# Layer 2 (multi-head attention): semaphore waits thinned and re-based across the gather, fill, projection, softmax and scan stages

A Trainium2 kernel in raw Bass, reviewed for correctness before it was run.

## The reference

~~~python
import numpy as np
import jax
import jax.numpy as jnp
def _softmax(x, axis=-1):
    return jax.nn.softmax(x, axis=axis)
def _gelu(x):
    return jax.nn.gelu(x, approximate=True)
def _silu(x):
    return jax.nn.silu(x)
def _sigmoid(x):
    return jax.nn.sigmoid(x)
def _layernorm(x, axis=-1, eps=1e-05):
    m = jnp.mean(x, axis=axis, keepdims=True)
    v = jnp.var(x, axis=axis, keepdims=True)
    return (x - m) / jnp.sqrt(v + eps)
def _scatter_add(tgt, idx, src, axis=0):
    return tgt.at[idx].add(src)
def _segment_sum(src, seg, n):
    return jax.ops.segment_sum(src, seg, n)
kernel_name = 'mk_gnn_resnorm_d4_gnn_r16_d47cf1'
def setup_inputs(seed: int=0):
    np.random.seed(seed)
    _w = jnp.asarray
    def _rec_inputs():
        import jax
        import jax.numpy as jnp
        _gk = jax.random.key(seed)
        x = -0.000202 + 1 * jax.random.normal(jax.random.fold_in(_gk, 1), (6250, 64), jnp.float32)
        _s = jax.random.randint(jax.random.fold_in(_gk, 2), (50000,), 0, 6250, jnp.int32)
        _d = jax.random.randint(jax.random.fold_in(_gk, 3), (50000,), 0, 6250, jnp.int32)
        _loop = jnp.arange(6250, dtype=jnp.int32)
        src = jnp.concatenate([_s, _d, _loop])
        dst = jnp.concatenate([_d, _s, _loop])
        _o = jnp.argsort(dst, stable=True)
        src = src[_o]
        dst = dst[_o]
        edge_type_16 = jax.random.randint(jax.random.fold_in(_gk, 13), (106250,), 0, 16, jnp.int32)
        edge_type_8 = jax.random.randint(jax.random.fold_in(_gk, 14), (106250,), 0, 8, jnp.int32)
        return (x, src, dst, edge_type_16, edge_type_8)
    x, src, dst, edge_type_16, edge_type_8 = _rec_inputs()
    def _L0_gnn_setup():
        import jax, jax.numpy as jnp
        import numpy as np
        N_NODES = 6250
        N_EDGES = 62500
        D_IN = 64
        D_OUT = 64
        N_RELS = 16
        key = jax.random.key(seed)
        k1, k2, k3, k4, k5 = jax.random.split(key, 5)
        feat = jax.random.normal(k1, (N_NODES, D_IN), dtype=jnp.float32)
        weight = jax.random.normal(k2, (N_RELS, D_IN, D_OUT), dtype=jnp.float32) * 0.05
        src = jax.random.randint(k3, (N_EDGES,), 0, N_NODES)
        dst = jax.random.randint(k4, (N_EDGES,), 0, N_NODES)
        etypes = jax.random.randint(k5, (N_EDGES,), 0, N_RELS)
        return {'feat': feat, 'weight': weight, 'src': src, 'dst': dst, 'etypes': etypes}
    _L0_gnn_all = _L0_gnn_setup()
    _L0_gnn_in = {k: v for k, v in _L0_gnn_all.items() if k in ('weight',)}
    del _L0_gnn_all
    def _L1_gnn_setup():
        import jax, jax.numpy as jnp
        import numpy as np
        N_NODES = 3125
        N_EDGES = 50000
        FEAT_DIM = 64
        key = jax.random.key(seed)
        k1, k2, k3 = jax.random.split(key, 3)
        x = jax.random.normal(k1, (N_NODES, FEAT_DIM), dtype=jnp.float32)
        beta = jnp.ones((1,), dtype=jnp.float32)
        row_index = jnp.sort(jax.random.randint(k2, (N_EDGES,), 0, N_NODES, dtype=jnp.int32))
        col_index = jax.random.randint(k3, (N_EDGES,), 0, N_NODES, dtype=jnp.int32)
        return {'x': x, 'beta': beta, 'row_index': row_index, 'col_index': col_index}
    _L1_gnn_all = _L1_gnn_setup()
    _L1_gnn_in = {k: v for k, v in _L1_gnn_all.items() if k in ('beta',)}
    del _L1_gnn_all
    def _L2_gnn_setup():
        import jax, jax.numpy as jnp
        import numpy as np
        N = 3125
        E = 50000
        H = 6
        F_IN = 64
        F_OUT = 64
        NEG_SLOPE = 0.2
        key = jax.random.key(seed)
        k1, k2, k3, k4, k5 = jax.random.split(key, 5)
        x = jax.random.normal(k1, (N, F_IN), jnp.float32)
        edge_idx = jax.random.randint(k2, (2, E), 0, N, dtype=jnp.int64)
        scale = 1.0 / np.sqrt(F_IN)
        W_l = jax.random.normal(k3, (F_IN, H * F_OUT), jnp.float32) * scale
        W_r = jax.random.normal(k4, (F_IN, H * F_OUT), jnp.float32) * scale
        att = jax.random.normal(k5, (H, F_OUT), jnp.float32) * scale
        bias = jnp.zeros((F_OUT,), jnp.float32)
        return {'x': x, 'edge_idx': edge_idx, 'W_l': W_l, 'W_r': W_r, 'att': att, 'bias': bias}
    _L2_gnn_all = _L2_gnn_setup()
    _L2_gnn_in = {k: v for k, v in _L2_gnn_all.items() if k in ('W_l', 'W_r', 'att', 'bias')}
    del _L2_gnn_all
    def _L3_gnn_setup():
        import jax, jax.numpy as jnp
        import numpy as np
        N_NODES = 6250
        N_EDGES = 100000
        IN_FEAT = 64
        OUT_FEAT = 64
        NUM_RELS = 8
        NUM_BASES = 2
        key = jax.random.key(seed)
        k_feat, k_w, k_c, k_lw, k_src, k_dst, k_et = jax.random.split(key, 7)
        feat = jax.random.normal(k_feat, (N_NODES, IN_FEAT), dtype=jnp.float32)
        bound = 1.0 / np.sqrt(IN_FEAT)
        W = jax.random.uniform(k_w, (NUM_BASES, IN_FEAT, OUT_FEAT), dtype=jnp.float32, minval=-bound, maxval=bound)
        coeff = jax.random.normal(k_c, (NUM_RELS, NUM_BASES), dtype=jnp.float32)
        h_bias = jnp.zeros((OUT_FEAT,), dtype=jnp.float32)
        loop_weight = jax.random.normal(k_lw, (IN_FEAT, OUT_FEAT), dtype=jnp.float32) * (1.0 / np.sqrt(IN_FEAT))
        src = jax.random.randint(k_src, (N_EDGES,), 0, N_NODES, dtype=jnp.int32)
        dst = jax.random.randint(k_dst, (N_EDGES,), 0, N_NODES, dtype=jnp.int32)
        etypes = jax.random.randint(k_et, (N_EDGES,), 0, NUM_RELS, dtype=jnp.int32)
        return {'feat': feat, 'W': W, 'coeff': coeff, 'h_bias': h_bias, 'loop_weight': loop_weight, 'src': src, 'dst': dst, 'etypes': etypes}
    _L3_gnn_all = _L3_gnn_setup()
    _L3_gnn_in = {k: v for k, v in _L3_gnn_all.items() if k in ('W', 'coeff', 'h_bias', 'loop_weight')}
    del _L3_gnn_all
    return {'x': x, 'src': src, 'dst': dst, 'edge_type_16': edge_type_16, 'edge_type_8': edge_type_8, 'L0_gnn_weight': _L0_gnn_in['weight'], 'L1_gnn_beta': _L1_gnn_in['beta'], 'L2_gnn_W_l': _L2_gnn_in['W_l'], 'L2_gnn_W_r': _L2_gnn_in['W_r'], 'L2_gnn_att': _L2_gnn_in['att'], 'L2_gnn_bias': _L2_gnn_in['bias'], 'L3_gnn_W': _L3_gnn_in['W'], 'L3_gnn_coeff': _L3_gnn_in['coeff'], 'L3_gnn_h_bias': _L3_gnn_in['h_bias'], 'L3_gnn_loop_weight': _L3_gnn_in['loop_weight']}
def reference(x, src, dst, edge_type_16, edge_type_8, L0_gnn_weight, L1_gnn_beta, L2_gnn_W_l, L2_gnn_W_r, L2_gnn_att, L2_gnn_bias, L3_gnn_W, L3_gnn_coeff, L3_gnn_h_bias, L3_gnn_loop_weight):
    import jax
    import jax.numpy as jnp
    def _L0_gnn_ref(feat, weight, src, dst, etypes):
        import jax, jax.numpy as jnp
        import numpy as np
        N_NODES = 6250
        N_EDGES = 62500
        D_IN = 64
        D_OUT = 64
        N_RELS = 16
        h = feat[src]
        n_rels = weight.shape[0]
        e, d_out = (h.shape[0], weight.shape[2])
        def step(m, rw):
            r, w_r = rw
            mask = jnp.where(etypes == r, 1.0, 0.0).astype(h.dtype)
            m = m + mask[:, None] * (h @ w_r)
            return (m, None)
        m0 = jnp.zeros((e, d_out), dtype=h.dtype)
        m, _ = jax.lax.scan(step, m0, (jnp.arange(n_rels), weight))
        out = jax.ops.segment_sum(m, dst, num_segments=feat.shape[0])
        return out
    def _L1_gnn_ref(x, beta, row_index, col_index):
        import jax, jax.numpy as jnp
        import numpy as np
        N_NODES = 3125
        N_EDGES = 50000
        FEAT_DIM = 64
        N = x.shape[0]
        eps = 1e-08
        xn = x * jax.lax.rsqrt(jnp.sum(x * x, axis=-1, keepdims=True) + eps)
        att = beta[0] * jnp.sum(xn[row_index] * xn[col_index], axis=-1)
        m = jax.ops.segment_max(att, row_index, num_segments=N)
        m = jnp.where(jnp.isfinite(m), m, 0.0)
        e = jnp.exp(att - m[row_index])
        denom = jax.ops.segment_sum(e, row_index, num_segments=N)
        alpha = e / jnp.maximum(denom[row_index], 1e-16)
        out = jax.ops.segment_sum(alpha[:, None] * x[col_index], row_index, num_segments=N)
        return out
    def _L2_gnn_ref(x, edge_idx, W_l, W_r, att, bias):
        import jax, jax.numpy as jnp
        import numpy as np
        N = 3125
        E = 50000
        H = 6
        F_IN = 64
        F_OUT = 64
        NEG_SLOPE = 0.2
        n = x.shape[0]
        loops = jnp.arange(n, dtype=edge_idx.dtype)
        src = jnp.concatenate([edge_idx[0], loops])
        dst = jnp.concatenate([edge_idx[1], loops])
        gl = (x @ W_l).reshape(n, H, F_OUT)
        gr = (x @ W_r).reshape(n, H, F_OUT)
        s = jax.nn.leaky_relu(gl[src] + gr[dst], NEG_SLOPE)
        e = jnp.einsum('ehf,hf->eh', s, att)
        m = jax.ops.segment_max(e, dst, num_segments=n)
        p = jnp.exp(e - m[dst])
        denom = jax.ops.segment_sum(p, dst, num_segments=n)
        alpha = p / (denom[dst] + 1e-16)
        msg = alpha[:, :, None] * gl[src]
        out = jax.ops.segment_sum(msg, dst, num_segments=n)
        out = out.mean(axis=1) + bias
        return jax.nn.selu(out)
    def _L3_gnn_ref(feat, W, coeff, h_bias, loop_weight, src, dst, etypes):
        import jax, jax.numpy as jnp
        import numpy as np
        N_NODES = 6250
        N_EDGES = 100000
        IN_FEAT = 64
        OUT_FEAT = 64
        NUM_RELS = 8
        NUM_BASES = 2
        n_nodes, in_feat = feat.shape
        num_bases = coeff.shape[1]
        out_feat = W.shape[-1]
        msg = coeff[etypes][:, :, None] * feat[src][:, None, :]
        agg = jax.ops.segment_sum(msg, dst, num_segments=n_nodes)
        h = agg.reshape(n_nodes, num_bases * in_feat) @ W.reshape(num_bases * in_feat, out_feat)
        h = h + h_bias
        h = h + feat @ loop_weight
        return h
    edge_index = jnp.stack([src, dst])
    x = _layernorm(x + _L0_gnn_ref(x, L0_gnn_weight, src, dst, edge_type_16), axis=-1)
    x = _layernorm(x + _L1_gnn_ref(x, L1_gnn_beta, src, dst), axis=-1)
    x = _layernorm(x + _L2_gnn_ref(x, edge_index, L2_gnn_W_l, L2_gnn_W_r, L2_gnn_att, L2_gnn_bias), axis=-1)
    x = _layernorm(x + _L3_gnn_ref(x, L3_gnn_W, L3_gnn_coeff, L3_gnn_h_bias, L3_gnn_loop_weight, src, dst, edge_type_8), axis=-1)
    return x
_drawn_inputs = setup_inputs
def setup_inputs(seed=0):
    import zlib
    import numpy as np
    out = dict(_drawn_inputs(seed))
    spreads = {'L2_gnn_bias': (0.0, 0.1), 'L3_gnn_h_bias': (0.0, 0.295)}
    factors = {}
    for name, (base, spread) in spreads.items():
        noise = np.random.default_rng([zlib.crc32(name.encode()), seed]).standard_normal(out[name].shape)
        drawn = base * np.exp(spread * noise) if base else spread * noise
        out[name] = jnp.asarray(drawn.astype(out[name].dtype))
    for name, factor in factors.items():
        out[name] = (out[name] * factor).astype(out[name].dtype)
    return out
~~~

## The kernel before

This version passed the check below.

Parts that the change does not touch are left out, as marked.

~~~python
import math
from contextlib import ExitStack
import concourse.bass as bass
from concourse import mybir
P = 128
D = 64
N = 6250
NL = 49
NN = P * NL
E = 106250
NC = 832
EP = P * NC
CH = 16
NCH = NC // CH
R0 = 16
R3 = 8
NBS = 2
H = 6
HW = H * 65
RW = HW + H
R1 = 65 + D
BIG = 1e30
SKIP = 200000.0
GN = 7
NG = NL // GN
NB = (NN + 511) // 512
HV = 4
NX = 6
N1 = 5
NGR = CH // 4
FR = 5
N0 = 8
RA = 4
LAM, ALP = 1.0507009873554805, 1.6732632423543772
HF = ((1999, 8), (1361, 9), (1733, 7), (1117, 10), (1871, 6), (1553, 9))
TWINS = [(a_, b_) for a_ in range(len(HF)) for b_ in range(a_)]
NPR = len(TWINS)
# ... lines 38 to 49 left out
def gathered_before(L, b):
    late = sum(16 * CH // 2 for n in (N0, N1)[0:L] if b == (NCH - 1) % n)
    return sum(16 * CH // h * len(range(b // h, NCH, n)) for n, h in ((N0, 1), (N1, 1), (NX, 2), (4, 1))[0:L] if b // h < n) - late
def stored_before(L, b):
    late = sum(m for l, (m, n) in enumerate(((16, N0), (16, 3), (48, 2))[0:L]) if b == (NCH - 1) % n)
    return sum(16 * len(range(b, NCH, n)) for n in (N0, 3, 2, 3)[0:L] if b < n) + late
# ... lines 56 to 59 left out
def build(nc, x, src, dst, et16, et8, w0, beta, wl, wr, att, bias2, w3, coeff, hbias, loopw, out):
# ... lines 61 to 63 left out
    ALU = mybir.AluOpType
    ACT = mybir.ActivationFunctionType
    AX = mybir.AxisListType.X
    def dram(name, shape, dt=F32):
        return nc.dram_tensor(name, shape, dt).ap()
# ... lines 69 to 79 left out
    with ExitStack() as ctx:
# ... lines 81 to 89 left out
        names += ["gx", "cx", "st", "sc", "co", "cf"]
        names += [f"g_{i}" for i in range(2 * NX)] + [f"s_{i}" for i in range(N0)]
        names += [f"ys{i}" for i in range(4)] + [f"nod_{i}" for i in range(2)]
        S = {n: ctx.enter_context(nc.semaphore("k_" + n)) for n in names}
        def sb(name, shape, dt=F32):
            return ctx.enter_context(nc.sbuf_tensor(name, shape, dt))
# ... lines 96 to 101 left out
        X = sb("X", [P, NL, D])
        R = sb("R", [P, NL, D])
# ... lines 104 to 108 left out
        KH = sb("KH", [P, P])
        LOH = sb("LOH", [P, NL])
# ... lines 111 to 123 left out
        WB = sb("WB", [P, D])
        LW = sb("LW", [P, 2, D])
        WLR = sb("WLR", [P, H * D])
        WS = sb("WS", [D, H * D])
# ... lines 128 to 141 left out
        ARENA = 38400
        AR = sb("AR", [P, ARENA])
# ... lines 144 to 154 left out
        PS = [ctx.enter_context(nc.psum_tensor(f"ps{i}", [P, 512], F32)) for i in range(8)]
        def load(e, o, i, sem):
            e.dma_start(o, i, allow_slow_non_contiguous=True).then_inc(S[sem], 16)
        def gather(o, table, idx, sem):
            g.indirect_dma_start(out=o, out_offset=None, in_=table,
                                 in_offset=bass.IndirectOffsetOnAxis(ap=idx, axis=0)).then_inc(S[sem], 16)
        def scatter(table, i, idx, sem):
            g.indirect_dma_start(out=table, out_offset=bass.IndirectOffsetOnAxis(ap=idx, axis=0), in_=i, in_offset=None,
                                 bounds_check=EP - 1, oob_is_err=False).then_inc(S[sem], 16)
        def chunk_view(st, c):
# ... lines 165 to 171 left out
        AF = AR[:, 0:NC * 2].bitcast(I32)
# ... lines 173 to 182 left out
        dlo = arena(4000, NC).bitcast(I32)
        pf, cont, key, df_, eqn, inv, pos, eqc = (sm[:, k:k + 1] for k in range(3, 11))
        dg = arena(6000, 2, P)
        ohh = arena(17400, CH * 98 // 2).bitcast(BF16).rearrange("p (j a) -> p j a", j=CH)
# ... lines 187 to 193 left out
        HS = arena(20000, len(HF), NC).bitcast(I32)
        HD = arena(20000 + len(HF) * NC, len(HF), NC).bitcast(I32)
# ... lines 196 to 199 left out
        IO = arena(5000, NN).bitcast(I32)
        CN = arena(5000 + NN, NN)
        JJ = arena(5000 + 2 * NN, NN)
        RR = arena(5000 + 3 * NN, NC, 4).bitcast(I32)
# ... lines 204 to 271 left out
        def masks_v(e, c, k):
            e.wait_ge(S["pl"], 5)
            c.then(lambda: v.tensor_copy(pf, pidx))
            c.up(v.tensor_copy(df_, Df[:, 0:1]))
            c.up(v.tensor_tensor(eqn, Df[:, NC - 1:NC], dnf, ALU.is_equal))
            c.then(lambda: v.tensor_scalar(inv, pf, 126.5, None, op0=ALU.is_lt))
            c.then(lambda: v.tensor_tensor(cont, eqn, inv, ALU.mult))
            c.then(lambda: v.tensor_scalar(key, Df[:, NC - 1:NC], 1.0, None, op0=ALU.add))
# ... lines 280 to 291 left out
            c.then(lambda: v.reduce_sum(eqc, scr, AX))
            c.then(lambda: v.tensor_scalar(pos, pf, float(NC), -1.0, op0=ALU.mult, op1=ALU.add))
            c.then(lambda: v.tensor_tensor(pos, pos, eqc, ALU.add))
            c.then(lambda: v.tensor_copy(fixg[:], pos))
# ... lines 296 to 329 left out
        def carries_v(e, c):
            c.hold()
            v.tensor_scalar(ramps, ident[:], pf, None, op0=ALU.mult).then_inc(S["tl"], 1)
            e.wait_ge(S["pmd"], 1)
            c.then(lambda: v.tensor_scalar(upto, PS[1][:, 2 * P:3 * P], float(NL), key, op0=ALU.mult, op1=ALU.is_le))
# ... lines 335 to 400 left out
        NBUF = 4
        GB = arena(13200, NBUF, CH * D)
# ... lines 403 to 422 left out
        def gates0_a(e, i):
            c, j0, n = UN0[i]
            e.wait_ge(S["init"], 13)
            if n == CH and i >= 2:
                e.wait_ge(S["sc"], scans_upto(UN0, D, i - 1))
# ... lines 428 to 456 left out
        def linear_chunk_g(e, tab, idx, c):
            b = c % N0
            buf = ring0(c)
            if c >= N0:
                e.wait_ge(S[f"s_{b}"], 16 * (c // N0))
                if c - N0 + 1 < FR:
                    e.wait_ge(S["lin0"], lin_at(c - N0 + 1, 0))
                elif c - N0 + 1 == FR:
                    e.wait_ge(S["st"], 1)
            for j in range(CH):
# ... lines 467 to 474 left out
        def linear_chunk_v(e, c):
            buf, prev = ring0(c), ring0(c - 1)
            e.wait_ge(S["rc"], 24 * (c + 1))
            for j in range(CH):
                if c == 0 and j == 0:
                    continue
                if c or j > 1:
                    e.wait_ge(S["lin0"], lin_at(c, j) - 1)
                v.scalar_tensor_tensor(out=buf[:, j, :], in0=buf[:, j - 1, :] if j else prev[:, CH - 1, :],
                                       scalar=gf[:, c * CH + j:c * CH + j + 1], in1=buf[:, j, :],
                                       op0=ALU.mult, op1=ALU.add).then_inc(S["lin0"], 1)
        def linear_chunk_y(e, st, c):
            if c < FR:
                e.wait_ge(S["lin0"], lin_at(c, CH - 1))
                load(e, columns_view(st, c * CH, CH), ring0(c).rearrange("p j d -> p (j d)"), f"s_{c % N0}")
            for i, (cu, j0, n) in enumerate(UN0):
                if cu == c:
                    e.wait_ge(S["co"], i + 1)
                    load(e, columns_view(st, c * CH + j0, n), ring0(c)[:, j0:j0 + n, :].rearrange("p j d -> p (j d)"),
                         f"s_{c % N0}")
        Tl0 = t0v(len(UN0) - 1)[:, :, CH // 2 - 1]
        Z0 = arena(20000, 2, CH * RA * D)
        zT0 = arena(28192, 2, 1024)
        WAB = arena(30300, 2, RA * D)
# ... lines 499 to 502 left out
        YB = ((4, 5), (6, 1))
# ... lines 504 to 571 left out
        def stored_all(e, L, n):
            more = (16, 16, 48, 16)[L]
            for b in range(n):
                e.wait_ge(S[f"s_{b}"], stored_before(L, b) + 16 * len(range(b, NCH, n)) + (more if b == (NCH - 1) % n else 0))
        def node_gathers(L, q, NBt, st):
            nb = NBt[:, q % 2, :].rearrange("p (l d) -> p l d", l=GN)
# ... lines 578 to 690 left out
        def gates1_a(e, c):
            if c >= 3:
                e.wait_ge(S["sc"], raised("sc", 1) + 3 * (c - 2))
            else:
                e.wait_ge(S["init"], 16)
            gates_a(gx1(c), c * CH, CH).then_inc(S["gx"], 1)
        def summed1_a(e, c):
            e.wait_ge(S["sc"], raised("sc", 1) + 3 * (c + 1))
            if c >= 3:
                e.wait_ge(S[f"s_{c % 3}"], stored_before(1, c % 3) + 16 * (c // 3))
            n = CH // 2 if c == NCH - 1 else CH
            Sv = S1[:, c % 3, :].rearrange("p (j d) -> p j d", j=CH)
# ... lines 703 to 746 left out
        def soft1(e, c, i):
# ... lines 748 to 758 left out
            if i <= 1:
                m = v.tensor_tensor(TM1[:, :, 32 * i:32 * i + 32], Gv[:, :, 32 * i:32 * i + 32],
                                    xf1(c, i).rearrange("p d j -> p j d"), ALU.mult)
            elif i == 2:
                m = v.reduce_sum(e1, TM1, AX)
            elif i == 3:
                m = v.tensor_tensor(e1, e1, Gv[:, :, D], ALU.mult)
            elif i == 4:
                m = v.tensor_tensor_scan(mf1, Bn[:, c * CH:(c + 1) * CH], e1, Sp[:, CH - 1, 65:66] if c else -BIG,
                                         ALU.add, ALU.max)
            elif i == 5:
                m = v.tensor_tensor_scan(m1[:, ::-1], Bn[:, c * CH + 1:(c + 1) * CH + 1][:, ::-1], mf1[:, ::-1],
                                         -BIG, ALU.add, ALU.max)
            elif i == 6:
                m = v.tensor_tensor(pe_[:, 0:CH], e1, m1, ALU.subtract)
            elif i == 7:
                m = v.scalar_tensor_tensor(out=pe_[:, CH:CH + 1], in0=Sp[:, CH - 1, 65:66], scalar=Bn[:, c * CH:c * CH + 1],
                                           in1=m1[:, 0:1], op0=ALU.add, op1=ALU.subtract)
            else:
                if c >= 3:
                    e.wait_ge(S[f"s_{c % 3}"], stored_before(1, c % 3) + 16 * (c // 3))
                m = v.tensor_copy(Sv[:, :, 65], m1)
            m.then_inc(S["q1"], 1)
# ... lines 782 to 815 left out
        KE = arena(15400, P)
        LOE = arena(15600, NL)
# ... lines 818 to 823 left out
        def ends_v(e, c):
            c.hold()
            v.tensor_scalar(ramp1, ident[:], pf, None, op0=ALU.mult).then_inc(S["el"], 1)
            c.then(lambda: v.tensor_tensor(ke, df_, inv, ALU.subtract))
            e.wait_ge(S["ep"], 1)
# ... lines 829 to 853 left out
        def layer1_v(e):
            for bank in (5, 6, 7):
                v.memset(PS[bank][:], 0.0).then_inc(S["init"], 1)
            ends_v(e, vc)
            for i in range(4):
# ... lines 859 to 902 left out
        def layer1_y(e):
            for c in range(NCH):
                e.wait_ge(S["q1"], q1_at(c + 1))
                n = CH // 2 if c == NCH - 1 else CH
                for j in range(0, CH, n):
                    e.wait_ge(S["co"], raised("co", 1) + c + 1 + j // n)
                    load(e, columns_view(s1, c * CH + j, n), S1[:, c % 3, j * 66:(j + n) * 66], f"s_{c % 3}")
        def mend_tiles(heads, base):
            aw = heads * 65
# ... lines 912 to 919 left out
        def mend_max_v(e, c, L, Tl, heads, base, i):
# ... lines 921 to 931 left out
            if i < nb:
                k_ = min(3, heads - 3 * i)
                c.then(lambda: v.tensor_tensor(mk[:, 3 * i:3 * i + k_, :], PS[i][:, 0:k_ * P].rearrange("p (a b) -> p a b", b=P),
                                               bc(msk[:].unsqueeze(1), [P, k_, P]), ALU.add))
            elif i == nb:
                c.then(lambda: v.tensor_reduce(res, mk, AX, ALU.max))
            else:
                c.hold()
                v.tensor_tensor(mseg, ml, mseg, ALU.subtract).then_inc(S["mv"], 1)
        def mend_soft_v(e, c, L, Tl, heads, base):
            aw = heads * 65
            fr, dgm, mk, Ts, mseg, mc, Mx, w1, w2 = mend_tiles(heads, base)
            e.wait_ge(*((S["co"], raised("co", 2)) if L == 1 else (S["t2"], NC - 1)))
            e.wait_ge(S["ma"], 3 * L - 2)
            Tv = Tl[:, 0:aw].rearrange("p (h d) -> p h d", h=heads)
# ... lines 947 to 992 left out
        WP = arena(30000, 2, 3 * P)
        VP = arena(30800, 2, 32)
# ... lines 995 to 1041 left out
        def own_e_t(e, u):
# ... lines 1043 to 1053 left out
            if u:
                e.wait_ge(S["or"], u)
            for i in range(n):
                m = t.transpose(PS[7][:, i * P:(i + 1) * P], eto[:, u % 2, i * P:(i + 1) * P], ident[:])
            m.then_inc(S["of"], 1)
        def own_e_a(e, u):
            w_ = (4 - u % 2) * P
            e.wait_ge(S["oe"], u + 1)
            if u >= 2:
                e.wait_ge(S["of"], u - 1)
            s.copy(eto[:, u % 2, 0:w_], PS[6][:, 0:w_]).then_inc(S["ofo"], 1)
        def own_r_v(e, u):
            q, hf = divmod(u, 2)
            n = 4 - hf
            view = PS[7][:, 0:n * P].rearrange("p (i t x) -> p i x t", i=n, t=4)[:, :, 0:H, :]
            cols = slice(q * GN + hf, q * GN + hf + 2 * n - 1, 2)
            e.wait_ge(S["of"], u + 1)
            v.reduce_sum(es[:, cols, :], view, AX).then_inc(S["or"], 1)
        XS = arena(0, NX, CH * P)
        xi2 = arena(12300, P)
        S2 = arena(13312, 2, CH * RW)
        XT2 = arena(25984, 6, 512)
        RL2 = arena(29056, 5, 3 * 512)
        eb = arena(36736, H, CH)
        mf2 = arena(36832, H, CH)
        mb2 = arena(36928, H, CH)
        Bb = arena(37024, H * CH + 1)
        Bf = Bb[:, 0:H * CH].rearrange("p (h j) -> p h j", h=H)
        pf2 = arena(37216, 2, H * (CH + 1))
        pw2 = PS[5][:, 0:H * (CH + 1)]
        tmp2 = PS[5][:, 112:112 + HW].rearrange("p (h d) -> p h d", h=H)
        ETs = arena(37810, 512)
        logits = PS[7][:].rearrange("p (i q x) -> p x q i", i=4, q=4)[:, 0:H]
        B2 = 4 * CH * P
        T2 = S2[:, (NCH - 1) % 2, :].rearrange("p (j d) -> p j d", j=CH)[:, CH - 1, :]
        def xsv(c):
            return XS[:, c % NX, :].rearrange("p (j d) -> p j d", j=CH)
        def s2v(c):
            return S2[:, c % 2, :].rearrange("p (j d) -> p j d", j=CH)
        def p2v(c):
            return pf2[:, c % 2, 0:H * CH].rearrange("p (h j) -> p h j", h=H)
        def q2_at(c):
            return 6 * c - 2 if c else 0
        def p2_end(c):
            return 9 * c + 8
        def g2_chunk(e, c, general):
            for j in range(CH):
                if c >= NX and j % 2 == 0:
                    e.wait_ge(S["p2"], p2_end(c - NX) - 7 + j // 2)
                    e.wait_ge(S["ap"], 33 * (c - NX) + 1 + 2 * (j + 2))
                sem = f"g_{2 * (c % NX) + j // 8}"
                gather(xsv(c)[:, j, :], xt2, Si[:, c * CH + j:c * CH + j + 1], "to" if general else sem)
            if general:
                e.wait_ge(S["to"], 16 * CH * (NCH + c + 1))
                for j in range(CH):
                    gather(xsv(c)[:, j, D:P], xd, Dd[:, c * CH + j:c * CH + j + 1], f"g_{2 * (c % NX) + j // 8}")
        def fill2(e, c, j):
            cur, prv = xsv(c), xsv(c - 1)
            if j % 8 == 0:
                k = 2 * (c % NX) + j // 8
                e.wait_ge(S[f"g_{k}"], gathered_before(2, k) + 8 * CH * (c // NX + 1))
            if c == 0 and j == 0:
                e.wait_ge(S["xdi"], 32)
                v.tensor_copy(cur[:, 0, D:P], xi2[:, 0:D]).then_inc(S["f2"], 1)
                return
            e.wait_ge(S["f2"], 16 * c + j)
            v.copy_predicated(cur[:, j, D:P], bc(gi[:, c * CH + j:c * CH + j + 1], [P, D]),
                              cur[:, j - 1, D:P] if j else prv[:, CH - 1, D:P]).then_inc(S["f2"], 1)
        def pt_t(e, u):
            c, q = divmod(u, NGR)
            if q % 2 == 0:
                e.wait_ge(S["f2"], 16 * c + 4 * q + 8)
            if u >= 2:
                e.wait_ge(S["at"], u - 1)
            for i in range(4):
                m = t.transpose(PS[u % 2][:, i * P:(i + 1) * P], xsv(c)[:, 4 * q + i, :], ident[:])
            m.then_inc(S["pt"], 1)
        def pt_a(e, u):
            e.wait_ge(S["pt"], u + 1)
            if u >= 6:
                e.wait_ge(S["pe"], (u - 6) // NGR + 1)
            s.copy(XT2[:, u % 6, :], PS[u % 2][:]).then_inc(S["at"], 1)
        def pm_t(e, u, ch):
            k = 3 * u + ch
            if ch == 0:
                e.wait_ge(S["at"], u + 1)
            if k >= 3:
                e.wait_ge(S["ar"], k - 2)
            t.matmul(PS[2 + k % 3][:], WLR[:, ch * P:(ch + 1) * P], XT2[:, u % 6, :], start=True, stop=True).then_inc(S["pm"], 1)
        def pm_a(e, u, ch):
            k = 3 * u + ch
            e.wait_ge(S["pm"], k + 1)
            if ch == 0 and u >= 5:
                e.wait_ge(S["pe"], (u - 5) // NGR + 1)
            s.activation(RL2[:, u % 5, ch * 512:(ch + 1) * 512], PS[2 + k % 3][:], ACT.Relu).then_inc(S["ar"], 1)
        def pe_t(e, c, ch):
            if ch == 0 and c:
                e.wait_ge(S["ae"], c)
            for q in range(NGR):
                u = c * NGR + q
                e.wait_ge(S["ar"], 3 * u + 3)
                w_, m_ = (A8[:, ch, :], RL2[:, u % 5, ch * 512:(ch + 1) * 512]) if ch < 3 else (Vm[:], XT2[:, u % 6, :])
                m = t.matmul(PS[6][32 * q:32 * q + 32, :], w_, m_, start=(ch == 0), stop=(ch == 3))
            if ch == 3:
                m.then_inc(S["pe"], 1)
        def pe_a(e, c):
            e.wait_ge(S["pe"], c + 1)
            if c:
                e.wait_ge(S["pf"], c)
            s.copy(ETs, PS[6][:]).then_inc(S["ae"], 1)
        def pf_t(e, c):
            e.wait_ge(S["ae"], c + 1)
            if c:
                e.wait_ge(S["q2"], q2_at(c - 1) + (5 if c > 1 else 4))
            for i in range(4):
                m = t.transpose(PS[7][:, i * P:(i + 1) * P], ETs[:, i * P:(i + 1) * P], ident[:])
            m.then_inc(S["pf"], 1)
        def pf_a(e, c):
            e.wait_ge(S["pf"], c + 1)
            s.copy(eb.rearrange("p h (q i) -> p h q i", q=4), logits).then_inc(S["ab"], 1)
        def chunk2_t(e, c):
            for q in range(NGR):
                u = c * NGR + q
                pt_t(e, u)
                if u == 0:
                    continue
                for ch in range(3):
                    pm_t(e, u - 1, ch)
                    if c and q == 1:
                        pe_t(e, c - 1, ch)
                if c and q == 1:
                    pe_t(e, c - 1, 3)
                    pf_t(e, c - 1)
        def chunk2_a(e, c, i):
            q, k = divmod(i, 4)
            if i == 16:
                if c:
                    pe_a(e, c - 1)
                return
            if i == 17:
                if c:
                    pf_a(e, c - 1)
                return
            u = c * NGR + q
            if k == 0:
                pt_a(e, u)
            elif u:
                pm_a(e, u - 1, k - 1)
        A_ORDER = (0, 1, 2, 3, 4, 5, 6, 7, 16, 17, 8, 9, 10, 11, 12, 13, 14, 15)
        def soft2(e, c, i):
            Sp = s2v(c - 1)
            pq = pf2[:, c % 2, H * CH:H * CH + H]
            if c == 0 and i in (1, 5):
                return
            n = q2_at(c) + (i - 1 if c == 0 and i else i)
            if n:
                e.wait_ge(S["q2"], n)
            if i == 0:
                e.wait_ge(S["ab"], c + 1)
                e.wait_ge(S["init"], 17)
                if c:
                    e.wait_ge(S["am"], c)
                m = v.tensor_copy(Bf[:, :, 1:CH], bc(Bn[:, c * CH + 1:(c + 1) * CH].unsqueeze(1), [P, H, CH - 1]))
            elif i == 1:
                m = v.scalar_tensor_tensor(out=eb[:, :, 0], in0=Sp[:, CH - 1, HW:], scalar=Bn[:, c * CH:c * CH + 1],
                                           in1=eb[:, :, 0], op0=ALU.add, op1=ALU.max)
            elif i == 2:
                m = v.tensor_tensor_scan(mf2.rearrange("p h j -> p (h j)"), Bf.rearrange("p h j -> p (h j)"),
                                         eb.rearrange("p h j -> p (h j)"), -BIG, ALU.add, ALU.max)
            elif i == 3:
                m = v.tensor_tensor_scan(mb2.rearrange("p h j -> p (h j)")[:, ::-1], Bb[:, 1:][:, ::-1],
                                         mf2.rearrange("p h j -> p (h j)")[:, ::-1], -BIG, ALU.add, ALU.max)
            elif i == 4:
                m = v.tensor_tensor(p2v(c).rearrange("p h (q i) -> p h q i", q=4), logits,
                                    mb2.rearrange("p h (q i) -> p h q i", q=4), ALU.subtract)
            else:
                m = v.scalar_tensor_tensor(out=pq, in0=Sp[:, CH - 1, HW:], scalar=Bn[:, c * CH:c * CH + 1],
                                           in1=mb2[:, :, 0], op0=ALU.add, op1=ALU.subtract)
            m.then_inc(S["q2"], 1)
        def exp2_a(e, c):
            n_ = H * (CH + 1) if c else H * CH
            e.wait_ge(S["q2"], q2_at(c + 1))
            if c:
                e.wait_ge(S["p2"], p2_end(c - 1))
            s.activation(pw2[:, 0:n_], pf2[:, c % 2, 0:n_], ACT.Exp).then_inc(S["ax"], 1)
            s.activation(pf2[:, c % 2, 0:n_], pf2[:, c % 2, 0:n_], ACT.Exp).then_inc(S["ax"], 1)
            if c >= 2:
                e.wait_ge(S[f"s_{c % 2}"], stored_before(2, c % 2) + 16 * (c // 2))
            if c >= 2:
                e.wait_ge(S["p2"], p2_end(c - 2) + 1)
            s.copy(s2v(c)[:, :, HW:].rearrange("p j h -> p h j"), mb2).then_inc(S["am"], 1)
        def carry2(e, c):
            pq = pw2[:, H * CH:H * CH + H]
            e.wait_ge(S["ax"], 2 * c + 1)
            e.wait_ge(S["t2"], 16 * c - 1)
            v.tensor_tensor(tmp2, s2v(c - 1)[:, CH - 1, 0:HW].rearrange("p (h d) -> p h d", h=H),
                            bc(pq.unsqueeze(2), [P, H, 65]), ALU.mult).then_inc(S["p2"], 1)
        def px2(e, c, k):
            n = HV
            cols = slice(2 * k, 2 * k + 2)
            pe_ = pw2[:, 0:H * CH].rearrange("p (h j) -> p j h", h=H)
            if k == 0:
                e.wait_ge(S["ax"], 2 * c + 1)
                if c >= 2:
                    e.wait_ge(S[f"s_{c % 2}"], stored_before(2, c % 2) + 16 * (c // 2))
            v.tensor_tensor(s2v(c)[:, cols, 0:n * 65].rearrange("p j (h d) -> p j h d", h=n)[:, :, :, 0:D],
                            bc(xsv(c)[:, cols, 0:D].unsqueeze(2), [P, 2, n, D]),
                            bc(pe_[:, cols, 0:n].unsqueeze(3), [P, 2, n, D]), ALU.mult).then_inc(S["p2"], 1)
        def px2_a(e, c, i):
            Sv, pe_ = s2v(c), p2v(c)
            if i == 0:
                if c >= 2:
                    e.wait_ge(S[f"s_{c % 2}"], stored_before(2, c % 2) + 16 * (c // 2))
                    e.wait_ge(S["p2"], p2_end(c - 2) + 1)
                e.wait_ge(S["ax"], 2 * c + 2)
                s.copy(Sv[:, :, 0:HW].rearrange("p j (h d) -> p j h d", h=H)[:, :, :, D].rearrange("p j h -> p h j"),
                       pe_).then_inc(S["ap"], 1)
                return
            j, h = divmod(i - 1, H - HV)
            h += HV
            s.activation(Sv[:, j, h * 65:h * 65 + D], xsv(c)[:, j, 0:D], ACT.Copy, scale=pe_[:, h, j:j + 1]).then_inc(S["ap"], 1)
        def step2(e, c, j):
            if c == 0 and j == 0:
                return
            Sv = s2v(c)
            if j % 2 == 0 or (c == 0 and j == 1):
                e.wait_ge(S["p2"], p2_end(c) - 7 + j // 2)
            e.wait_ge(S["ap"], 33 * c + 1 + 2 * (j + 1))
            if c or j > 1:
                e.wait_ge(S["t2"], 16 * c + j - 1)
            if j == 0:
                m = v.tensor_tensor(Sv[:, 0, 0:HW], Sv[:, 0, 0:HW], tmp2.rearrange("p h d -> p (h d)"), ALU.add)
            else:
                m = v.scalar_tensor_tensor(out=Sv[:, j, 0:HW], in0=Sv[:, j - 1, 0:HW],
                                           scalar=gf[:, c * CH + j:c * CH + j + 1], in1=Sv[:, j, 0:HW],
                                           op0=ALU.mult, op1=ALU.add)
            m.then_inc(S["t2"], 1)
        def layer2_v(e):
            vc.hold()
            v.memset(Bb, -BIG).then_inc(S["init"], 1)
            for c in range(4):
                for j in range(CH):
                    fill2(e, c, j)
            for i in range(6):
                soft2(e, 0, i)
            for c in range(NCH):
                if c:
                    carry2(e, c)
                px2(e, c, 0)
                for j in range(CH):
                    if c + 4 < NCH:
                        fill2(e, c + 4, j)
                    step2(e, c, j)
                    if j % 2 == 0 and j + 2 < CH:
                        px2(e, c, j // 2 + 1)
                    if c + 1 < NCH and j >= CH - 8 and j - (CH - 8) < 6:
                        soft2(e, c + 1, j - (CH - 8))
                    if c == NCH - 1 and j < 13:
                        if j == 0:
                            e.wait_ge(S["am"], NCH)
                        mend_max_v(e, vc, 2, T2, H, B2, j)
        def layer2_a(e):
            for c in range(2):
                for i in A_ORDER:
                    chunk2_a(e, c, i)
            exp2_a(e, 0)
            at = 0
            for n, i in enumerate(A_ORDER):
                chunk2_a(e, 2, i)
                while at * 18 < (n + 1) * 33:
                    px2_a(e, 0, at)
                    at += 1
            for c in range(NCH - 1):
                if c == NCH - 3:
                    for ch in range(3):
                        pm_a(e, NCH * NGR - 1, ch)
                exp2_a(e, c + 1)
                at = 0
                for n, i in enumerate(A_ORDER):
                    if c + 3 < NCH:
                        chunk2_a(e, c + 3, i)
                    elif c == NCH - 3 and n in (7, 9):
                        (pe_a if n == 7 else pf_a)(e, NCH - 1)
                    while at * 18 < (n + 1) * 33:
                        px2_a(e, c + 1, at)
                        at += 1
        def layer2_t(e):
            for c in range(NCH):
                chunk2_t(e, c)
            for ch in range(3):
                pm_t(e, NCH * NGR - 1, ch)
            for ch in range(4):
                pe_t(e, NCH - 1, ch)
# ... lines 1347 to 1352 left out
        def layer2_y(e):
            for c in range(NCH):
                e.wait_ge(S["am"], c + 1)
                n = CH // 4 if c == NCH - 1 else CH
                for j in range(0, CH, n):
                    e.wait_ge(S["t2"], 16 * c + j + n - 1)
                    load(e, columns_view(s2, c * CH + j, n), S2[:, c % 2, j * RW:(j + n) * RW], f"s_{c % 2}")
        N2 = arena(13312, 2, GN * RW)
        U = arena(20200, 2, GN * H * D)
        TU = arena(28400, GN, H * D)
# ... lines 1363 to 1365 left out
        RO = arena(36000, GN, D)
        KW, KF, HT = 10, 9, 3
# ... lines 1368 to 1422 left out
        UB = [(b0, min(4, 3 * GN - b0)) for b0 in range(0, 3 * GN, 4)]
# ... lines 1424 to 1507 left out
        def gates3_a(e, i):
            c, j0, n = UN3[i]
            e.wait_ge(S["init"], 20 if n == CH else 21)
            if n == CH and i >= 2:
                e.wait_ge(S["sc"], raised("sc", 3) + scans_upto(UN3, W3, i - 1))
            gates_a(gx3(i), c * CH + j0, n).then_inc(S["gx"], 1)
        def summed3_a(e, i):
            c, j0, n = UN3[i]
            e.wait_ge(S["sc"], raised("sc", 3) + scans_upto(UN3, W3, i + 1))
            if c >= 3:
                e.wait_ge(S[f"s_{c % 3}"], stored_before(3, c % 3) + 16 * (c // 3))
            s.copy(s3v(c)[:, j0:j0 + n, :], sum3(i).rearrange("p x j -> p j x")).then_inc(S["co"], 1)
        def weight3_v(e, i, k):
# ... lines 1521 to 1525 left out
            if k == 0:
                m = v.tensor_tensor(oh, bc(E8[:, at:at + n].unsqueeze(2), [P, n, R3]),
                                    bc(rel.unsqueeze(1), [P, n, R3]), ALU.is_equal)
            elif k == 1:
                m = v.tensor_tensor(pr.rearrange("p b (j r) -> p b j r", r=R3), bc(oh.unsqueeze(1), [P, NBS, n, R3]),
                                    bc(cov.unsqueeze(2), [P, NBS, n, R3]), ALU.mult)
# ... lines 1532 to 1576 left out
        def basis_chunk_y(e, i):
            c, j0, n = UN3[i]
            e.wait_ge(S["co"], raised("co", 3) + i + 1)
            load(e, columns_view(s3, c * CH + j0, n), s3v(c)[:, j0:j0 + n, :].rearrange("p j d -> p (j d)"), f"s_{c % 3}")
        def turn3_t(e, q):
            if q:
# ... lines 1583 to 1672 left out
        def _(e):
# ... lines 1674 to 1695 left out
            load(e, WB[:], w3.rearrange("b i o -> (b i) o"), "wts")
            e.wait_ge(S["init"], 9)
            for hf in range(2):
                load(e, LW[hf * D:hf * D + D, hf, :], loopw, "wts")
# ... lines 1700 to 1702 left out
            load(e, attb.rearrange("p h o -> p (h o)"), attf.partition_broadcast(P), "wts")
            e.wait_ge(S["init"], 8)
            load(e, s0[EP:EP + 1, :], zr1[0:1, 0:D], "zrow")
            load(e, s3[EP:EP + 1, :], zrow[0:1, 0:NBS * D], "zrow")
            load(e, s1[EP:EP + 1, :], zr1[:], "zrow")
            load(e, s2[EP:EP + 1, :], zrow[:], "zrow")
            e.wait_ge(S["init"], 4)
            for c in range(NCH):
                if c == FR + 38:
# ... lines 1712 to 1735 left out
            with e.If(oneway2 != 0):
                e.wait_ge(S["xt"], 64 * NG)
                e.wait_ge(S["or"], 2 * NG)
                exchange_y(e, 2, X)
            layer2_y(e)
# ... lines 1741 to 1768 left out
        def _(e):
            e.wait_ge(S["init"], 1)
            g.affine_select(out=ident[:], in_=ones[:], compare_op=ALU.is_equal, fill=0.0, base=0, pattern=[[-1, P]],
                            channel_multiplier=1).then_inc(S["pl"], 1)
# ... lines 1773 to 1830 left out
        def _(e):
# ... lines 1832 to 1880 left out
            own_e_a(e, 2 * NG - 1)
            e.wait_ge(S["or"], 2 * NG)
            s.preload_act_table_set("natural_log_exp_and_others")
            layer2_a(e)
# ... lines 1885 to 1915 left out
        def twin_v(e, i):
# ... lines 1917 to 1935 left out
            if i == 0:
                vc.then(lambda: v.tensor_tensor(hj, Si[:], Dd[:], ALU.is_equal))
            elif i == 1:
                vc.then(lambda: v.tensor_tensor(hj, hj, gf[:], ALU.add))
            elif i == 2:
                vc.then(lambda: v.tensor_scalar(hj, hj, 0.5, None, op0=ALU.is_lt))
            elif i == 3:
                vc.then(lambda: v.reduce_sum(acc[:, NPR:NPR + 1], hj[:, 1:NC], AX))
        @block.vector
        def _(e):
            for c in (vc, rc, xc, n0c, n1c, n3c, wvc, fc, tuc):
                c.e = e
            v.memset(ones[:], 1.0).then_inc(S["init"], 1)
            v.memset(W0[0:D, R0 * D:], 0.0).then_inc(S["init"], 1)
            v.memset(W0[D:P, 0:R0 * D], 0.0).then_inc(S["init"], 1)
            v.memset(zt, 0.0).then_inc(S["init"], 1)
            v.memset(zrow[:], 0.0).then_inc(S["init"], 1)
            e.wait_ge(S["init"], 5)
            v.memset(zrow[0:1, HW:], -BIG).then_inc(S["init"], 1)
            v.memset(zr1[:], 0.0).then_inc(S["init"], 1)
            e.wait_ge(S["init"], 7)
            v.memset(zr1[0:1, 65:66], -BIG).then_inc(S["init"], 1)
            v.memset(LW[:], 0.0).then_inc(S["init"], 1)
            e.wait_ge(S["si"], 16)
            v.tensor_scalar(Si[:], Si[:], -1.0, float(NN - 1), op0=ALU.mult, op1=ALU.add).then_inc(S["sx"], 1)
# ... lines 1961 to 1999 left out
            for bank in (2, 3, 4, 5):
                v.memset(PS[bank][:], 0.0).then_inc(S["init"], 1)
            masks_v(e, vc, 0)
            carries_v(e, vc)
# ... lines 2004 to 2070 left out
            n1c.hold()
            e.wait_ge(S["or"], 2 * NG)
            oneway2 = e.value_load(flag[0:1, 1:2])
            with e.If(oneway2 != 0):
# ... lines 2075 to 2098 left out
            for bank in (5, 6, 1):
                v.memset(PS[bank][:], 0.0).then_inc(S["init"], 1)
            for k in range(3):
                weight3_v(e, 0, k)
            for i, (c, j0, n) in enumerate(UN3):
# ... lines 2104 to 2106 left out
                if c == 8 + NG:
                    v.memset(PS[3][:], 0.0).then_inc(S["init"], 1)
            vc.hold()
            e.wait_ge(S["sc"], raised("sc", 3) + scans_upto(UN3, W3, len(UN3)))
# ... lines 2111 to 2116 left out
        def _(e):
            e.wait_ge(S["init"], 3)
            e.wait_ge(S["bad"], 1)
            t.matmul(PS[0][:, 0:1], ones[:], bad, start=True, stop=True).then_inc(S["pbad"], 1)
# ... lines 2121 to 2166 left out
            own_e_t(e, 2 * NG - 1)
            e.wait_ge(S["or"], 2 * NG)
            oneway2 = e.value_load(flag[0:1, 1:2])
            with e.If(oneway2 != 0):
# ... lines 2171 to 2184 left out
_INS = ["x", "src", "dst", "edge_type_16", "edge_type_8", "L0_gnn_weight", "L1_gnn_beta", "L2_gnn_W_l", "L2_gnn_W_r",
        "L2_gnn_att", "L2_gnn_bias", "L3_gnn_W", "L3_gnn_coeff", "L3_gnn_h_bias", "L3_gnn_loop_weight"]
def kernel(**inputs):
# ... lines 2188 to 2192 left out
    for name in _INS:
        a = np.ascontiguousarray(inputs[name])
        if name == "x":
            a = np.concatenate([np.zeros((NN - N, D), a.dtype), a[::-1]])
        elif name == "dst":
            a = np.concatenate([np.full((EP - E,), N, a.dtype), a[::-1], np.zeros((NC,), a.dtype)])
        elif name == "src":
            a = np.concatenate([np.full((EP - E,), N, a.dtype), a[::-1]])
        elif name in ("edge_type_16", "edge_type_8"):
            a = np.concatenate([np.zeros((EP - E,), a.dtype), a[::-1]])
        arrays["in_" + name] = a
        args.append(nc.dram_tensor("in_" + name, a.shape, mybir.dt.from_np(a.dtype), kind="ExternalInput").ap())
    args.append(nc.dram_tensor("out_0", (NN, D), mybir.dt.float32, kind="ExternalOutput").ap())
# ... lines 2206 to 2209 left out
~~~

## The change

The layer-2 pipeline spends sequencer time on waits that other waits already imply. The change drops those and moves others to a semaphore that covers several hazards at once. Gathers wait on the scan count `t2` instead of on `p2` and `ap`. Fills and scan steps, which alternate on the Vector engine, share their waits. TensorE and ScalarE rely on the order in which each engine issues its work.

~~~diff
--- before.py
+++ after.py
@@ -1098,10 +1098,9 @@
             return 9 * c + 8
         def g2_chunk(e, c, general):
             for j in range(CH):
                 if c >= NX and j % 2 == 0:
-                    e.wait_ge(S["p2"], p2_end(c - NX) - 7 + j // 2)
-                    e.wait_ge(S["ap"], 33 * (c - NX) + 1 + 2 * (j + 2))
+                    e.wait_ge(S["t2"], 16 * (c - NX) + j + 1)
                 sem = f"g_{2 * (c % NX) + j // 8}"
                 gather(xsv(c)[:, j, :], xt2, Si[:, c * CH + j:c * CH + j + 1], "to" if general else sem)
             if general:
                 e.wait_ge(S["to"], 16 * CH * (NCH + c + 1))
@@ -1115,52 +1114,56 @@
             if c == 0 and j == 0:
                 e.wait_ge(S["xdi"], 32)
                 v.tensor_copy(cur[:, 0, D:P], xi2[:, 0:D]).then_inc(S["f2"], 1)
                 return
-            e.wait_ge(S["f2"], 16 * c + j)
+            if c < 4:
+                e.wait_ge(S["f2"], 16 * c + j)
+            elif j % 2:
+                e.wait_ge(S["t2"], 16 * (c - 4) + j - 1)
+            else:
+                e.wait_ge(S["f2"], 16 * c + j)
             v.copy_predicated(cur[:, j, D:P], bc(gi[:, c * CH + j:c * CH + j + 1], [P, D]),
                               cur[:, j - 1, D:P] if j else prv[:, CH - 1, D:P]).then_inc(S["f2"], 1)
         def pt_t(e, u):
             c, q = divmod(u, NGR)
             if q % 2 == 0:
                 e.wait_ge(S["f2"], 16 * c + 4 * q + 8)
-            if u >= 2:
-                e.wait_ge(S["at"], u - 1)
+            if u == 2:
+                e.wait_ge(S["at"], 1)
             for i in range(4):
                 m = t.transpose(PS[u % 2][:, i * P:(i + 1) * P], xsv(c)[:, 4 * q + i, :], ident[:])
             m.then_inc(S["pt"], 1)
         def pt_a(e, u):
             e.wait_ge(S["pt"], u + 1)
-            if u >= 6:
+            if u >= 6 and u % NGR == 2:
                 e.wait_ge(S["pe"], (u - 6) // NGR + 1)
             s.copy(XT2[:, u % 6, :], PS[u % 2][:]).then_inc(S["at"], 1)
         def pm_t(e, u, ch):
             k = 3 * u + ch
-            if ch == 0:
-                e.wait_ge(S["at"], u + 1)
+            if ch == 0 and u == 0:
+                e.wait_ge(S["at"], 1)
             if k >= 3:
                 e.wait_ge(S["ar"], k - 2)
             t.matmul(PS[2 + k % 3][:], WLR[:, ch * P:(ch + 1) * P], XT2[:, u % 6, :], start=True, stop=True).then_inc(S["pm"], 1)
         def pm_a(e, u, ch):
             k = 3 * u + ch
             e.wait_ge(S["pm"], k + 1)
-            if ch == 0 and u >= 5:
+            if ch == 0 and u >= 5 and u % NGR == 1:
                 e.wait_ge(S["pe"], (u - 5) // NGR + 1)
             s.activation(RL2[:, u % 5, ch * 512:(ch + 1) * 512], PS[2 + k % 3][:], ACT.Relu).then_inc(S["ar"], 1)
         def pe_t(e, c, ch):
-            if ch == 0 and c:
-                e.wait_ge(S["ae"], c)
+            if ch == 0:
+                if c:
+                    e.wait_ge(S["ae"], c)
+                e.wait_ge(S["ar"], 3 * NGR * (c + 1))
             for q in range(NGR):
                 u = c * NGR + q
-                e.wait_ge(S["ar"], 3 * u + 3)
                 w_, m_ = (A8[:, ch, :], RL2[:, u % 5, ch * 512:(ch + 1) * 512]) if ch < 3 else (Vm[:], XT2[:, u % 6, :])
                 m = t.matmul(PS[6][32 * q:32 * q + 32, :], w_, m_, start=(ch == 0), stop=(ch == 3))
             if ch == 3:
                 m.then_inc(S["pe"], 1)
         def pe_a(e, c):
             e.wait_ge(S["pe"], c + 1)
-            if c:
-                e.wait_ge(S["pf"], c)
             s.copy(ETs, PS[6][:]).then_inc(S["ae"], 1)
         def pf_t(e, c):
             e.wait_ge(S["ae"], c + 1)
             if c:
@@ -1205,15 +1208,14 @@
             pq = pf2[:, c % 2, H * CH:H * CH + H]
             if c == 0 and i in (1, 5):
                 return
             n = q2_at(c) + (i - 1 if c == 0 and i else i)
-            if n:
+            if i > 1:
                 e.wait_ge(S["q2"], n)
             if i == 0:
                 e.wait_ge(S["ab"], c + 1)
-                e.wait_ge(S["init"], 17)
-                if c:
-                    e.wait_ge(S["am"], c)
+                if c == 0:
+                    e.wait_ge(S["init"], 17)
                 m = v.tensor_copy(Bf[:, :, 1:CH], bc(Bn[:, c * CH + 1:(c + 1) * CH].unsqueeze(1), [P, H, CH - 1]))
             elif i == 1:
                 m = v.scalar_tensor_tensor(out=eb[:, :, 0], in0=Sp[:, CH - 1, HW:], scalar=Bn[:, c * CH:c * CH + 1],
                                            in1=eb[:, :, 0], op0=ALU.add, op1=ALU.max)
@@ -1232,16 +1234,12 @@
             m.then_inc(S["q2"], 1)
         def exp2_a(e, c):
             n_ = H * (CH + 1) if c else H * CH
             e.wait_ge(S["q2"], q2_at(c + 1))
-            if c:
-                e.wait_ge(S["p2"], p2_end(c - 1))
             s.activation(pw2[:, 0:n_], pf2[:, c % 2, 0:n_], ACT.Exp).then_inc(S["ax"], 1)
             s.activation(pf2[:, c % 2, 0:n_], pf2[:, c % 2, 0:n_], ACT.Exp).then_inc(S["ax"], 1)
             if c >= 2:
                 e.wait_ge(S[f"s_{c % 2}"], stored_before(2, c % 2) + 16 * (c // 2))
-            if c >= 2:
-                e.wait_ge(S["p2"], p2_end(c - 2) + 1)
             s.copy(s2v(c)[:, :, HW:].rearrange("p j h -> p h j"), mb2).then_inc(S["am"], 1)
         def carry2(e, c):
             pq = pw2[:, H * CH:H * CH + H]
             e.wait_ge(S["ax"], 2 * c + 1)
@@ -1252,20 +1250,18 @@
             n = HV
             cols = slice(2 * k, 2 * k + 2)
             pe_ = pw2[:, 0:H * CH].rearrange("p (h j) -> p j h", h=H)
             if k == 0:
-                e.wait_ge(S["ax"], 2 * c + 1)
+                if c == 0:
+                    e.wait_ge(S["ax"], 1)
                 if c >= 2:
                     e.wait_ge(S[f"s_{c % 2}"], stored_before(2, c % 2) + 16 * (c // 2))
             v.tensor_tensor(s2v(c)[:, cols, 0:n * 65].rearrange("p j (h d) -> p j h d", h=n)[:, :, :, 0:D],
                             bc(xsv(c)[:, cols, 0:D].unsqueeze(2), [P, 2, n, D]),
                             bc(pe_[:, cols, 0:n].unsqueeze(3), [P, 2, n, D]), ALU.mult).then_inc(S["p2"], 1)
         def px2_a(e, c, i):
             Sv, pe_ = s2v(c), p2v(c)
             if i == 0:
-                if c >= 2:
-                    e.wait_ge(S[f"s_{c % 2}"], stored_before(2, c % 2) + 16 * (c // 2))
-                    e.wait_ge(S["p2"], p2_end(c - 2) + 1)
                 e.wait_ge(S["ax"], 2 * c + 2)
                 s.copy(Sv[:, :, 0:HW].rearrange("p j (h d) -> p j h d", h=H)[:, :, :, D].rearrange("p j h -> p h j"),
                        pe_).then_inc(S["ap"], 1)
                 return
@@ -1275,13 +1271,13 @@
         def step2(e, c, j):
             if c == 0 and j == 0:
                 return
             Sv = s2v(c)
-            if j % 2 == 0 or (c == 0 and j == 1):
-                e.wait_ge(S["p2"], p2_end(c) - 7 + j // 2)
+            if j == 0 or (c == 0 and j == 1):
+                e.wait_ge(S["p2"], p2_end(c) - 7)
+            elif j % 2 == 0 or c + 4 >= NCH:
+                e.wait_ge(S["t2"], 16 * c + j - 1)
             e.wait_ge(S["ap"], 33 * c + 1 + 2 * (j + 1))
-            if c or j > 1:
-                e.wait_ge(S["t2"], 16 * c + j - 1)
             if j == 0:
                 m = v.tensor_tensor(Sv[:, 0, 0:HW], Sv[:, 0, 0:HW], tmp2.rearrange("p h d -> p (h d)"), ALU.add)
             else:
                 m = v.scalar_tensor_tensor(out=Sv[:, j, 0:HW], in0=Sv[:, j - 1, 0:HW],
~~~

## The check

The check is the build for the chip, then a run in the instruction-level simulator with its race detector on. The run must end, and the outputs must be finite and agree with the reference within bounds. The ways it can end:

A. it passes
B. a data race: two accesses to the same memory (SBUF, PSUM or DRAM) that nothing orders, a PSUM bank conflict among them
C. a semaphore race: a wait that different increments can meet, or an increment or clear that is not ordered with a wait and can change what the wait sees
D. deadlock or hang: instructions wait on each other for ever, whether the build finds the cycle, the simulator stops, or the run times out
E. NaN or inf turns up in an output or on the way
F. wrong values: finite, but they differ from the reference by more than the check allows
G. a read of memory that was never written or still holds another tile's data, or an access out of bounds
H. the build refuses the kernel: no space, an operand or instruction that the hardware rules do not allow, or a check of the builder such as low-precision accumulation
I. the chip stops the program with an error

## The review, before the run

Constants used: CH = 16, NCH = 52, NGR = 4, NX = 6. `step2(0, 0)` returns without an increment, so `t2` reads 16c + j after `step2(c, j)`. `p2` reads 9c + 1 + k after `px2(c, k)`.

**Vector engine, fill chain (least trusted).** `fill2(c, j)` reads `cur[:, j - 1, D:P]`, which the previous fill wrote on the same engine. The old code always waited `f2 >= 16*c + j`. For c >= 4 and odd j the new wait is `e.wait_ge(S["t2"], 16 * (c - 4) + j - 1)`. The idea is that `step2(c-4, j-1)` is issued after `fill2(c, j-1)`, so its completion covers the fill.

- c = 4, j = 3: the wait is t2 >= 2. `step2(0, 2)` follows `fill2(4, 2)`, so this holds.
- c = 5, j = 1: the wait is t2 >= 16. `step2(1, 0)` follows `fill2(5, 0)`, so this holds.
- c = 4, j = 1: the wait is t2 >= 0. It is met from the start, because `step2(0, 0)` does not exist.

At the start of chunk 0 the Vector stream is `px2(0,0)`, `fill2(4,0)`, `px2(0,1)`, `fill2(4,1)`. `px2(0,1)` has k = 1 and waits on nothing. No wait therefore stands between the write of `xsv(4)[:, 0, D:P]` and its read by the next `copy_predicated`.

The Trainium skill's VectorE page says the pipeline drain does not make a same-engine read-after-write safe. It also reports that one intervening op cured the cases measured on silicon, so real values might survive. A race detector asks for an ordering edge, however. The old kernel placed such edges even where other ops intervened, and it does so for a plain write-after-write too (`zrow` memset, `wait_ge(S["init"], 5)`, memset).

**Vector engine, scan.**
- Odd `step2(c, j)` has no `t2` wait while c + 4 < NCH. The preceding odd `fill2` supplies t2 >= 16c + j - 1. Chunks 48 to 51 have no fills and keep their own wait.
- Even j > 0 waits for `step2(c, j-1)`, which is issued after `px2(c, j//2)`. In-order completion covers the product.
- `step2(0,1)` keeps p2 >= 1. `step2(c,0)` waits p2 >= 9c + 1, which covers `carry2`.

**Gather reuse.** t2 >= 16(c-6) + j + 1 means `step2(c-6, j+1)` is done. That step waited for ap >= 33(c-6) + 1 + 2(j+2) and follows `px2(c-6, j//2)`. Both products that read columns j and j+1, `px2` and `px2_a`, are covered. The fills run only four chunks ahead, so no cycle appears.

**TensorE and ScalarE.**
- `pm_t(u,0)`, u >= 1, waits ar >= 3u - 2, that is `pm_a(u-1,0)`, issued after `pt_a(u)`. XT2 is ready.
- `pt_t(u)`, u >= 3, follows `pm_t(u-2,0)`, which by the same argument covers `pt_a(u-2)`. PS[u%2] is free.
- The `pe` thresholds for XT2 and RL2 rise only at u % 4 == 2 and u % 4 == 1, which are exactly the waits kept.
- `pe_t` now waits ar >= 12(c+1) at ch 0. The old q = 3 wait asked for the same at ch 0, so there is no new deadlock.
- `pe_a` overwrites ETs after `pe_t(c,3)`, which TensorE issues after `pf_t(c-1)`.

**Softmax and PS[5].**
- `exp2_a(c)` waits for `soft2(c,5)`, issued at j = 13 of chunk c-1. `px2(c-1,7)` is issued at j = 12 and `carry2(c-1)` earlier, so pw2 and bank 5 are free.
- The `am` wait dropped from `soft2` is covered by `ab >= c + 1`, because `pf_a(c)` follows `exp2_a(c-1)` on ScalarE.
- `soft2` i = 1 does not read i = 0's output. i = 2 still waits for both.
- `px2_a` i = 0 inherits the store wait from `exp2_a`. `px2` k = 0 inherits `ax` from `carry2` when c > 0.

**Other.** Shapes, dtypes, addresses and arithmetic are unchanged. No increment was added or removed, and `t2` still ends at 831. Most removals assume that a later completion on one engine covers earlier ones. The transposes, where only the last of four increments, already rely on that for TensorE.

The one unclosed place is `fill2(4, 1)`, an unordered read after write in SBUF.

A 9%, B 84%, C 1%, D 1%, E 0.5%, F 1.5%, G 1%, H 1.5%, I 0.5%

Forecast: B

## The result

The version failed with a data race.

~~~text
RaceCondition: Single-core race (core 0)
READ(AR) without proper synchronization with prior op WRITE(AR) which is DVE instruction #2052, but this READ is only synchronized with DVE instructions through #2050.
Prior Instruction I-56594 : DVE CopyPredicated wait:S[k_f2]>=64 out=[dt.float32@AR_set+8256:[[38400, 128], [1, 64]]] in=[dt.int32@gf_set+64:[[832, 128], [0, 64]], dt.float32@AR_set+8128:[[38400, 128], [1, 64]]]  update:S[k_f2]++1
Current Instruction I-56597 : DVE CopyPredicated wait:S[k_t2]>=0 out=[dt.float32@AR_set+8384:[[38400, 128], [1, 64]]] in=[dt.int32@gf_set+65:[[832, 128], [0, 64]], dt.float32@AR_set+8256:[[38400, 128], [1, 64]]]  update:S[k_f2]++1
~~~

## The repair

A later version passed the same check. Against the failing version:

~~~diff
--- before.py
+++ after.py
@@ -1111,19 +1111,19 @@
             if j % 8 == 0:
                 k = 2 * (c % NX) + j // 8
                 e.wait_ge(S[f"g_{k}"], gathered_before(2, k) + 8 * CH * (c // NX + 1))
             if c == 0 and j == 0:
                 e.wait_ge(S["xdi"], 32)
                 v.tensor_copy(cur[:, 0, D:P], xi2[:, 0:D]).then_inc(S["f2"], 1)
                 return
             if c < 4:
                 e.wait_ge(S["f2"], 16 * c + j)
-            elif j % 2:
+            elif j % 2 and (c > 4 or j > 1):
                 e.wait_ge(S["t2"], 16 * (c - 4) + j - 1)
             else:
                 e.wait_ge(S["f2"], 16 * c + j)
             v.copy_predicated(cur[:, j, D:P], bc(gi[:, c * CH + j:c * CH + j + 1], [P, D]),
                               cur[:, j - 1, D:P] if j else prv[:, CH - 1, D:P]).then_inc(S["f2"], 1)
         def pt_t(e, u):
             c, q = divmod(u, NGR)
             if q % 2 == 0:
                 e.wait_ge(S["f2"], 16 * c + 4 * q + 8)
~~~

## Why

The faulty line is in `fill2`, in the branch for odd j once c reaches 4:

`e.wait_ge(S["t2"], 16 * (c - 4) + j - 1)`

Each fill after the first copies the previous column forward where `gi` is set. For j > 0, `fill2(c, j)` writes `cur[:, j, D:P]` and reads `cur[:, j - 1, D:P]`, which the previous fill wrote on the same engine. The old wait, `e.wait_ge(S["f2"], 16 * c + j)`, named that fill's completion directly. The new wait names it indirectly: `step2(c - 4, j - 1)` is issued after `fill2(c, j - 1)`, so its `t2` increment implies the fill is done.

That needs the step to exist. `step2` begins with `if c == 0 and j == 0: return`, so `step2(0, 0)` issues nothing. For c = 4, j = 1 the threshold is 16·0 + 1 − 1 = 0, and a wait for zero is met from the start.

The addresses and the waits in the message identify this trip. `XS = arena(0, NX, CH * P)` gives 2048 elements per chunk.
- The prior instruction writes AR+8256 = 4·2048 + 64, which is chunk 4, column 0, upper half. It reads AR+8128 = 3·2048 + 15·128 + 64, which is chunk 3, column 15, and waits `S[k_f2]>=64`. This is `fill2(4, 0)`.
- The current instruction writes AR+8384, chunk 4, column 1. It reads AR+8256 and waits `S[k_t2]>=0`. This is `fill2(4, 1)`.

The Vector order there is `soft2(0, 4)`, `px2(0, 0)`, `fill2(4, 0)`, `px2(0, 1)`, `fill2(4, 1)`. If the detector numbers Vector instructions consecutively, #2052 for `fill2(4, 0)` makes `soft2(0, 4)` #2050. That fits "only synchronized with DVE instructions through #2050". `px2(0, 0)` waits `ax >= 1`, and `exp2_a(0)` raises it only after `q2 >= 4`, the completion of `soft2(0, 4)`. Nothing later brings a newer Vector completion back to the Vector engine: `fill2(4, 0)` waits `f2 >= 64`, the completion of the earlier `fill2(3, 15)`, and `px2(0, 1)` has k = 1 and waits on nothing.

The repair changes one condition, to `elif j % 2 and (c > 4 or j > 1):`. Only c = 4, j = 1 changes branch, and it now waits `f2 >= 65`. `fill2(c, j)` leaves `f2` at 16c + j + 1, so 65 is exactly the completion of `fill2(4, 0)`. This is a real ordering edge between the write and the read, so it cures the race.

The other odd trips were sound and stay as they were. For c = 4, j = 3 the wait is t2 >= 2, met by `step2(0, 2)`, which follows `fill2(4, 2)`. For c = 5, j = 1 it is t2 >= 16, met by `step2(1, 0)`, which follows `fill2(5, 0)`.

The repair touches none of the other thinned waits (gathers, TensorE, ScalarE, `soft2`, `px2`, `step2`). The repaired version passed with its layer-2 text otherwise as in the failing version, so those removals had no part in the failure. The runs do not show what the outputs of the failing version would have been.

## On a chip

It might do no harm, but nothing guarantees that. The Trainium skill's VectorE page says the drain does not make a same-engine read-after-write safe, and also that one intervening Vector instruction removed the stale reads in the cases it measured; here `px2(0, 1)` stands between the two fills. If column 0 were read stale, wrong destination features could enter chunk 4 without any error; this was not run on a chip.

## The review in hindsight

The review named the exact pair and chose the right letter. What decided it was putting numbers into the new threshold at the first trip instead of stopping at the general argument: "c = 4, j = 1: the wait is t2 >= 0. It is met from the start, because `step2(0, 0)` does not exist."

It then wrote out the Vector order around that trip and checked that `px2(0,1)` "waits on nothing", which closed the last way an edge could have arisen. It also kept two questions apart: whether silicon would probably give the right value, and whether an ordering edge exists. The removals and new waits it judged safe all stand in the version that passed.

## What to carry to other kernels

When a wait on one semaphore is replaced by a wait on another that is meant to imply it, evaluate the new threshold at the first trip and at every trip where the producer is skipped. A threshold of zero orders nothing, and an early `return` in the producing function is one place to look for one. On the Vector engine, program order alone did not satisfy the race detector for a write followed by a read, even with another instruction between them.
